# A change to a kernel

A Trainium2 kernel in raw Bass. Each change is traced through the code before it is run; then its result is given, and at the end why.

## The inputs

From the reference program:

~~~python
kernel_name = 'mk_adj_resnorm_d2_adj_r2_380c8d'
~~~

The reference program's inputs, by name, type and shape:

~~~text
x: float32 [2048, 512]
adj: float32 [2048, 2048]
L0_gnn_rel_pair_index: int32 [10000, 2]
L0_gnn_Wq: float32 [512, 512]
L0_gnn_bq: float32 [512]
L0_gnn_Wk: float32 [512, 512]
L0_gnn_bk: float32 [512]
L1_gnn_W_seq: float32 [512, 512]
L1_gnn_a1: float32 [32]
L1_gnn_a2: float32 [32]
L1_gnn_W_out: float32 [512, 512]
L1_gnn_b_out: float32 [512]
~~~

## The kernel

This version passes the check below. Parts that the changes do not touch are left out, as marked.

~~~python
from contextlib import ExitStack
import numpy as np
import concourse.bass as bass
from concourse import mybir
ALU = mybir.AluOpType
ACT = mybir.ActivationFunctionType
X = mybir.AxisListType.X
F32 = mybir.dt.float32
F16 = mybir.dt.float16
BF16 = mybir.dt.bfloat16
I32 = mybir.dt.int32
P = 128
class Stage:
    def __init__(self, sem, steps):
        self.sem, self.n, self.at = sem, len(steps), {s: i for i, s in enumerate(steps)}
    def after(self, turn, step):
        return turn * self.n + (self.at[step] + 1)
def two_layer_graph_attention(nc, x, adj, pairs, Wq, bq, Wk, bk, W_seq, a1, a2, W_out, b_out, out):
    N, D = x.shape
    E = pairs.shape[0]
    NB = N // P
    KT = D // P
    H0, H1 = 8, 16
    D0, D1 = D // H0, D // H1
    HW = D1 + 1
    ROW = H1 * HW
# ... lines 27 to 46 left out
    with ExitStack() as ctx:
        def sb(name, shape, dt=F32):
            return ctx.enter_context(nc.sbuf_tensor(name, shape, dt))
        def sem(name):
            return ctx.enter_context(nc.semaphore(name))
        def part(buf, off, shape, dt=F32):
            n = 1
            for s in shape:
                n *= s
            words = n * (4 if dt in (F32, I32) else 2) // 4
            ap = buf[:, off:off + words]
            if dt != F32:
                ap = ap.bitcast(dt)
            names = " ".join(f"a{i}" for i in range(len(shape)))
            return ap.rearrange(f"p ({names}) -> p {names}", **{f"a{i}": s for i, s in enumerate(shape[:-1])}) \
                if len(shape) > 1 else ap
        adjbuf = sb("adjT", [P, NB * N // 2])
        arenaA = sb("arenaA", [P, NB * ROW])
        arenaB = sb("arenaB", [P, NB * D])
        arenaC = sb("arenaC", [P, NB * D])
        stage = sb("stage", [P, 2 * N])
        halves = sb("halves", [P, N])
        ident = sb("ident", [P, P])
        identh = sb("identh", [P, P], F16)
        ones = sb("ones", [P, P])
        before = sb("before", [P, P])
        nearer = sb("nearer", [P, FEWER], F16)
        lower = sb("lower", [P, 1])
# ... lines 75 to 81 stand in the diff
        prf = sb("prf", [P, T, 2])
        aidx = sb("aidx", [P, T], I32)
        acode = sb("acode", [P, T])
        avals = part(prbuf, 0, [T])
        pos = acode
        gid = sb("gid", [P, 1])
        nval = sb("nval", [P, 4])
        nvali = sb("nvali", [P, 1], I32)
        c8 = sb("c8", [P, 2, 8])
# ... lines 91 to 93 left out
        attv = sb("attv", [P, 3, H0])
# ... lines 95 to 100 left out
        bq_row = part(arenaA, 7664, [D])
        pair_bias = (bq_row, bk_row[:])
# ... lines 103 to 123 left out
        Wa = sb("Wa", [P, KT, 2, H1])
        a12 = sb("a12", [P, 2, D1])
        ps = ctx.enter_context(nc.psum_tensor("ps", [P, 8, 512], F32))
# ... lines 127 to 129 left out
        x_in = part(arenaA, 0, [NB, D])
        WT = part(arenaA, 0, [2, KT, D])
        xso = part(arenaA, 4096, [2, D])
        xsoT = part(arenaA, 5120, [2, KT, P])
        key = part(arenaA, 6144, [N], F16)
        top = part(arenaA, 7168, [2, 64], F16)
        junk = part(arenaA, 7296, [P], F16)
        offdiag = part(arenaA, 7600, [P], F16)
        key0 = part(adjbuf, 13 * 1024, [N], F16)
        top0 = part(adjbuf, 12 * 1024, [2, 64], F16)
        junk0 = part(adjbuf, 12 * 1024 + 64, [P], F16)
        offdiag0 = part(adjbuf, 12 * 1024 + 128, [P], F16)
# ... lines 142 to 148 stand in the diff
        diag2 = part(scores, 0, [2, FEWER])
        both = part(scores, 2 * FEWER, [P])
        dup = part(scores, 4 * FEWER, [FEWER])
        prior = part(scores, 5 * FEWER, [FEWER])
        diag = part(stage, 2176, [H0, FEWER])
        prod8 = part(stage, 2176, [H0, FEWER])
        xsplit = part(arenaB, 0, [2, NB, D], F16)
        x_late = part(arenaB, 0, [NB, D])
        x_soon = part(halves, 0, [4, D])
        Wraw = part(arenaC, 4096, [2, KT, D])
        ax = part(arenaC, 0, [NB, D])
        Wse = part(adjbuf, 14 * 1024, [KT, D])
        wtmp = part(adjbuf, 12 * 1024, [KT, H1, D1])
# ... lines 162 to 180 left out
        c_pr, c_w, c_b = sem("c_pr"), sem("c_w"), sem("c_b")
        c_x = [sem(f"c_x{q}") for q in range(4)]
        c_row = [sem("c_row0"), sem("c_row1")]
        c_av = [sem(f"c_av{k}") for k in range(2)]
        c_we, c_a12 = sem("c_we"), sem("c_a12")
        masks, cleared, idx_made = sem("masks"), sem("cleared"), sem("idx_made")
        high_done, low_done = sem("high_done"), sem("low_done")
        w_turned, w_evac_a = sem("w_turned"), sem("w_evac_a")
        row_cast, row_turned, row_evac, row_listed = (sem(n) for n in ("row_cast", "row_turned", "row_evac", "row_listed"))
# ... lines 190 to 196 stand in the diff
        a_gather, a_scatter = sem("a_gather"), sem("a_scatter")
        m_made, m_store, b_own, b_m = sem("m_made"), sem("m_store"), sem("b_own"), sem("b_m")
        w_made, w_store, c_gather = sem("w_made"), sem("w_store"), sem("c_gather")
        mx_made, e_made = sem("mx_made"), sem("e_made")
        again = [sem(f"again{q}") for q in range(4)]
        scaled, corr_laid, corr_made, summed = sem("scaled"), sem("corr_laid"), sem("corr_made"), sem("summed")
        var_made, root_made, x1_made = sem("var_made"), sem("root_made"), sem("x1_made")
        l1_load, wa_made = sem("l1_load"), sem("wa_made")
        x_turned, x_evac, seq_made, seq_saved, s12_saved = (
            sem(n) for n in ("x_turned", "x_evac", "seq_made", "seq_saved", "s12_saved"))
        s1_turned, s1_saved, s1_store = sem("s1_turned"), sem("s1_saved"), sem("s1_store")
        g_part, g_turned, g_diag, g_all = sem("g_part"), sem("g_turned"), sem("g_diag"), sem("g_all")
        args_made, exps_made = sem("args_made"), sem("exps_made")
        o_load, h_turned, h_evac, z_made, z_neg, z_exp, z_used = (
            sem(n) for n in ("o_load", "h_turned", "h_evac", "z_made", "z_neg", "z_exp", "z_used"))
        last_root, log_made, shift_made, fin_a = (sem(n) for n in ("last_root", "log_made", "shift_made", "fin_a"))
        bias_laid = sem("bias_laid")
# ... lines 214 to 220 stand in the diff
        A_pe = Stage(sem("A_pe"), [f"list{c}" for c in range(NCH)] + ["turn", "qk", "rows", "lead"])
        A_act = Stage(sem("A_act"), ["xT0", "xT1", "k"])
        B_dve = Stage(sem("B_dve"), ["cur", "idx", "hot", "mx", "d", "cap", "S", "one", "rec",
                                     "add", "end"])
        B_pe = Stage(sem("B_pe"), ["sum"])
        B_act = Stage(sem("B_act"), ["exp"])
        C_dve = Stage(sem("C_dve"), ["cur", "curS", "idx", "hot", "sp", "g", "nb", "w", "wx"]
                      + [f"add{b}" for b in range(NB)] + ["end"])
        C_pe = Stage(sem("C_pe"), [f"corr{b}" for b in range(NB)])
        A_pool = Stage(sem("A_pool"), ["first"])
        O1_pool = Stage(sem("O1_pool"), ["first"])
        O2_pool = Stage(sem("O2_pool"), ["first"])
        O1_dve = Stage(sem("O1_dve"), ["cur", "cidx", "end"])
        O2_dve = Stage(sem("O2_dve"), ["cur", "cidx", "blank", "keep", "rec", "end"])
        owner_zero, owner_clear = sem("owner_zero"), sem("owner_clear")
        B_pool = Stage(sem("B_pool"), ["first"])
        C_pool = Stage(sem("C_pool"), ["first"])
        L_dve = Stage(sem("L_dve"), ["seqh", "Fh"] + [f"{k}{j}" for j in range(NB) for k in ("t1_", "t2_", "p_")]
                      + ["rd", "hid", "end"])
        L_pe = Stage(sem("L_pe"), [f"j{j}" for j in range(NB)])
# ... lines 241 to 262 left out
        def how_many(eng):
            eng.wait_ge(nv_made, 1)
# ... lines 265 to 272 left out
        def bank(n, width=512):
            return ps[:, n, 0:width]
# ... lines 275 to 277 left out
        NW = 2 * KT
# ... lines 279 to 283 left out
        def last_half(c):
            return bank((7, 0)[c])[:, c * D // 2:(c + 1) * D // 2]
# ... lines 286 to 289 left out
        rows_of = part(arenaA, 0, [NB, ROW])
        seq = part(arenaA, 0, [NB, H1, HW])
# ... lines 292 to 294 left out
        Wx = part(stage, 0, [KT, 2, HC])
        xT = part(stage, 2304, [2, KT, P])
# ... lines 297 to 307 left out
        bad = sb("bad", [P, 4])
# ... lines 309 to 331 left out
        Wo = part(spare, 0, [KT, D])
        hT = part(spare, 2048, [2, KT, P])
# ... lines 334 to 342 left out
        def _(sp):
# ... lines 344 to 383 left out
            for k in range(KT - 1):
                load_wx(k, l1_load)
            send_row(NB - 1)
            load_wx(KT - 1, l1_load)
# ... lines 388 to 397 left out
            with sp.If(FEWER < count):
# ... lines 399 to 406 left out
                for k in range(KT):
# ... lines 408 to 442 left out
        def _(pool):
            g = nc.gpsimd
            g.memset(ident[:], 0.0).then_inc(masks, 1)
# ... lines 446 to 455 left out
            g.affine_select(out=ident[:], in_=ident[:], compare_op=ALU.not_equal, fill=1.0, base=0,
# ... lines 457 to 462 left out
            g.tensor_copy(identh[:], ident[:]).then_inc(masks, 1)
# ... lines 464 to 468 left out
                if t % GROUP == 0 and group >= 3:
                    pool.wait_ge(ax_made, group - 1)
                g.indirect_dma_start(out=avals[:, t:t + 1], out_offset=None, in_=adj_flat,
                                     in_offset=bass.IndirectOffsetOnAxis(ap=aidx[:, t:t + 1], axis=0)
                                     ).then_inc(c_av[group % 2], 16)
            g.memset(lower[:], 0.0).then_inc(masks, 1)
            pool.wait_ge(masks, 12)
            g.memset(lower[FEWER:P, :], -1.0).then_inc(masks, 1)
            pool.wait_ge(pair_step.sem, pair_step.after(0, "cur"))
# ... lines 478 to 484 stand in the diff
                pool.wait_ge(A_dve.sem, A_dve.after(u, "idx"))
                pass_gate(0, A_pool, "first")
                for w, src in ((0, x), (1, x)):
                    g.indirect_dma_start(out=xso[:, w, :], out_offset=None, in_=src,
                                         in_offset=bass.IndirectOffsetOnAxis(ap=curi[:, w:w + 1], axis=0)
                                         ).then_inc(a_gather, 16)
            def loop_put(u):
                pool.wait_ge(O1_dve.sem, O1_dve.after(u, "cidx"))
                pass_gate(1, O1_pool, "first")
# ... lines 494 to 507 left out
            def loop_c(u):
                pool.wait_ge(C_dve.sem, C_dve.after(u, "idx"))
                pass_gate(3, C_pool, "first")
                g.indirect_dma_start(out=xso[:, 1, :], out_offset=None, in_=x,
# ... lines 512 to 544 left out
        def _(pe):
# ... lines 546 to 555 left out
            def multiply(b, lo, hi):
                if lo == 0 and b < SENT:
                    pe.wait_ge(row_evac, 2 * (b + 1))
                if lo == 0 and b == 0:
                    pe.wait_ge(half_evac, 1)
                if lo == 0 and b >= SENT:
                    pe.wait_ge(row_sent[b % 2], sent(b))
                if lo == 0:
                    if b >= 2:
                        pe.wait_ge(ax_saved, b - 1)
                for j in range(lo, hi):
                    if b == 0:
                        pe.wait_ge(low_done, j + 1)
                    for w in range(2):
                        ins = t.matmul(bank(4 + b % 2), adjT[:, b, j, :], xsplit[:, w, j, :],
                                       start=(j == 0 and w == 0), stop=(j == NB - 1 and w == 1))
                if hi == NB:
                    ins.then_inc(ax_made, 1)
            def turn_weights(lo, hi):
                pe.wait_ge(c_w, 32)
                for g in range(lo, hi):
                    if g >= 2:
                        pe.wait_ge(w_evac_a, g - 1)
                    for n in range(4):
                        ins = t.transpose(bank(6 + g % 2)[:, n * P:(n + 1) * P],
                                          Wraw[:, g // KT, n, (g % KT) * P:(g % KT + 1) * P], ident[:])
                    ins.then_inc(w_turned, 1)
            def pair_offsets():
                pe.wait_ge(pair_step.sem, pair_step.after(0, "tot"))
                pe.wait_ge(w_evac_a, NW)
                t.matmul(ps[:, 6, 0:1], below[:], nval[:, 0:1], start=True, stop=True)
                t.matmul(ps[:, 6, 1:2], ones[:], nval[:, 1:2], start=True, stop=True).then_inc(pair_pe.sem, 1)
            def pair_list():
                pe.wait_ge(pair_step.sem, pair_step.after(0, "hot8"))
# ... lines 590 to 607 stand in the diff
                t.matmul(ps[:, 3, 256:256 + 2 * FEWER], ones[:], diag2.rearrange("p r e -> p (r e)"), start=True,
                         stop=True)
                pe.wait_ge(ue_made, 1)
                t.transpose(ps[:, 1, 0:P], Ue[:], ident[:]).then_inc(pair_pe.sem, 1)
            def pair_rows():
                pe.wait_ge(pair_step.sem, pair_step.after(0, "diag"))
                t.matmul(bank(6), ones[:], diag.rearrange("p r e -> p (r e)"), start=True,
                         stop=True).then_inc(pair_pe.sem, 1)
            def pair_sums():
                pe.wait_ge(pair_step.sem, pair_step.after(0, "akeep"))
                t.matmul(ps[:, 1, 128:137], both[0:FEWER, :], curS[0:FEWER, :], start=True, stop=True).then_inc(pair_pe.sem, 1)
            def pair_scatter():
                pe.wait_ge(pair_step.sem, pair_step.after(0, "vsel"))
                t.matmul(ps[:, 1, 192:240], Ue[0:FEWER, :], vsel[0:FEWER].rearrange("p c b -> p (c b)"), start=True,
                         stop=True).then_inc(pair_pe.sem, 1)
            def pe_sum_flags():
                pe.wait_ge(bad_made, 1)
                t.matmul(ps[:, 3, 64:65], ones[:], bad[:, 3:4], start=True, stop=True).then_inc(pair_pe.sem, 1)
            def count_rows():
# ... lines 627 to 630 left out
                t.matmul(ps[:, 1, 144:160], Up[:], deg[:, 2, :], start=True, stop=True).then_inc(pair_pe.sem, 1)
            Q = NB // 4
            for b in range(2):
                turn_rows(b)
            for q in range(4):
                for b in range(2):
                    multiply(b, q * Q, (q + 1) * Q)
                    if q == 3 and b == 0:
                        turn_rows(2)
            for b in range(2, NB - 2):
                if b == 3:
                    for k in range(4):
                        turn_weights(2 * k, 2 * k + 2)
                        multiply(b, 2 * k, 2 * k + 2)
                else:
                    multiply(b, 0, 2 * Q)
                if 2 < b and b + 1 < SENT:
                    turn_rows(b + 1)
                if b == 13:
                    pair_offsets()
                multiply(b, 2 * Q, 3 * Q)
                if b == 2:
                    turn_rows(3)
                if b == 13:
                    pair_list()
# ... lines 656 to 665 stand in the diff
            multiply(NB - 1, 0, 2)
            pair_sums()
            multiply(NB - 1, 2, 6)
            pair_scatter()
            multiply(NB - 1, 6, 11)
            def loop_a(u):
                D_, M_, S_ = A_dve, A_pe, A_act
                for c in range(NCH):
                    pe.wait_ge(D_.sem, D_.after(u, f"hot{c}"))
# ... lines 675 to 679 left out
                for w in range(2):
                    for k in range(KT):
                        ins = t.transpose(ps[:, 1 + w, k * P:(k + 1) * P], xso[:, w, k * P:(k + 1) * P], ident[:])
                ins.then_inc(M_.sem, 1)
                pe.wait_ge(S_.sem, S_.after(u, "xT1"))
                for w in range(2):
                    for k in range(KT):
                        t.matmul(bank(3 + w), xsoT[:, w, k, :], WT[:, w, k, :], start=(k == 0), stop=False)
                    ins = t.matmul(bank(3 + w), ones[0:1, :], pair_bias[w][0:1, :], start=False, stop=True)
# ... lines 689 to 696 left out
                for b in range(NB):
                    ins = t.matmul(ps[:, 1, b * H0:(b + 1) * H0], wide[:, b * P:(b + 1) * P], attv[:, 1, :],
# ... lines 699 to 706 left out
            def loop_c(u):
                pe.wait_ge(C_dve.sem, C_dve.after(u, "wx"))
                for b in range(NB):
                    if b >= 8:
                        pe.wait_ge(C_dve.sem, C_dve.after(u, f"add{b - 8}"))
                    t.matmul(bank(b % 8), wide[:, b * P:(b + 1) * P], xso[:, 0, :],
                             start=True, stop=True).then_inc(C_pe.sem, 1)
            def pe_many_pairs(count):
# ... lines 715 to 719 left out
                pe.wait_ge(slow_wload, 16 * (KT + 1))
            def correct(b):
# ... lines 722 to 724 left out
                t.matmul(bank(4 + b % 2), wide0[:, b * P:(b + 1) * P], xwh[:, 1, :],
                         start=False, stop=True, skip_group_check=True).then_inc(corr_made, 1)
            def turn_x1(b):
# ... lines 728 to 730 left out
                for k in range(KT):
                    ins = t.transpose(bank(b % 2)[:, k * P:(k + 1) * P], x1[:, b, k * P:(k + 1) * P], ident[:])
                ins.then_inc(x_turned, 1)
            def make_seq(b):
                pe.wait_ge(x_evac, b + 1)
                for s in range(2):
# ... lines 737 to 739 left out
                    for k in range(KT):
                        ins = t.matmul(half_bank(n), xT[:, b % 2, k, :], Wx[:, k, s, :], start=(k == 0),
                                       stop=(k == KT - 1))
# ... lines 743 to 752 left out
            def turn_hidden(b):
                if b >= 2:
                    pe.wait_ge(h_evac, b - 1)
                for k in range(KT):
                    ins = t.transpose(bank(4 + b % 2)[:, k * P:(k + 1) * P], hid[:, b, k * P:(k + 1) * P], ident[:])
                ins.then_inc(h_turned, 1)
            def project(b):
# ... lines 760 to 763 left out
                for k in range(KT):
                    ins = t.matmul(bank(6 + b % 2), hT[:, b % 2, k, :], Wo[:, k, :], start=False, stop=(k == KT - 1),
                                   skip_group_check=True)
                ins.then_inc(z_made, 1)
            def project_half(c):
# ... lines 769 to 771 left out
                for k in range(KT):
                    ins = t.matmul(last_half(c), hT[:, b % 2, k, :], Wo[:, k, c * D // 2:(c + 1) * D // 2], start=False,
                                   stop=(k == KT - 1), skip_group_check=True)
                ins.then_inc(z_made, 1)
            def pe_dense():
                pe.wait_ge(exps_made, 2)
                for k in range(2):
                    if k:
                        pe.wait_ge(s1_saved, 1)
                    for b in range(NB):
                        ins = t.transpose(ps[0:H1, b // 4, (b % 4) * P:(b % 4 + 1) * P], EF[:, k, b, :], ident[:])
# ... lines 783 to 792 left out
            def open_bank(k):
                t.matmul(bank(k), identh[:], iota[:, 0:512], start=True, stop=True).then_inc(opened, 1)
            def keep_busy(n):
                for _ in range(n):
                    t.matmul(bank(2), identh[:], iota[:, 0:512], start=True, stop=True)
            def pe_first_norm():
# ... lines 799 to 802 left out
                pe.wait_ge(l1_load, 16 * KT)
# ... lines 804 to 817 left out
                t.transpose(ps[0:H1, 6, 0:P], gm[:, 0, :], ident[:]).then_inc(g_turned, 1)
# ... lines 819 to 824 left out
            def pe_second_layer():
                misfit = misfits(pe)
                with pe.If(misfit < 1):
                    for b in range(NB):
# ... lines 829 to 838 left out
                        for k in range(1, GE):
                            pe.wait_ge(e_mul, weighed(b, k))
                            for c in range(2):
                                ins = t.matmul(bank(2 * (b % 2) + c, HALF), ehot[:, b % 2, k - 1, :],
# ... lines 843 to 853 left out
                with pe.If(0 < misfit):
                    pe_dense()
                    pe.wait_ge(L_dve.sem, L_dve.n * H1)
                    open_bank(6)
                    open_bank(7)
                    for b in range(NB):
                        turn_hidden(b)
                        project(b)
            count = how_many(pe)
# ... lines 863 to 870 stand in the diff
                multiply(NB - 1, 11, NB)
                pe_sum_flags()
                pe_many_pairs(count)
                pe.wait_ge(pairs_ready, 1)
                correct(0)
                pe_first_norm()
                pe_second_layer()
        @block.scalar
        def _(act):
# ... lines 880 to 896 left out
            def save_ax(b):
                act.wait_ge(ax_made, b + 1)
                s.copy(ax[:, b, :], bank(4 + b % 2)).then_inc(ax_saved, 1)
# ... lines 900 to 914 left out
            def block_step(b):
                if b + 1 < NB:
                    cast_row(b + 1)
                if b < SENT:
                    save_turned(b)
                if b > 3:
                    save_ax(b - 2)
                if b == 3:
                    for g in range(NW):
                        act.wait_ge(w_turned, g + 1)
                        s.copy(WT[:, g // KT, g % KT, :], bank(6 + g % 2)).then_inc(w_evac_a, 1)
# ... lines 926 to 933 stand in the diff
                act.wait_ge(pair_step.sem, pair_step.after(0, "mx8"))
                s.activation(pe8[:, 3, :], pe8[:, 2, :], ACT.Exp).then_inc(ex8_made, 1)
                s.activation(pe8[:, 4, :], pe8[:, 0, :], ACT.Exp, scale=-1.0).then_inc(ex8_made, 1)
                s.activation(pe8[:, 5, :], pe8[:, 0, :], ACT.Exp, scale=-1.0, bias=bias[:, 0:1]).then_inc(ex8_made, 1)
                s.activation(gate[:, 4:5], bias[:, 1:2], ACT.Sqrt)
                save_ax(NB - 2)
            for b in range(3, NB - 1):
                block_step(b)
            def loop_a(u):
                act.wait_ge(A_pe.sem, A_pe.after(u, "turn"))
                for w in range(2):
                    s.copy(xsoT[:, w].rearrange("p k e -> p (k e)"), bank(1 + w)).then_inc(A_act.sem, 1)
                act.wait_ge(A_pe.sem, A_pe.after(u, "qk"))
                s.copy(ksbm, bank(4)).then_inc(A_act.sem, 1)
            def loop_b(u):
                act.wait_ge(B_dve.sem, B_dve.after(u, "cap"))
                s.activation(attv[:, 1, :], attv[:, 0, :], ACT.Exp).then_inc(B_act.sem, 1)
            def act_many_pairs(count):
# ... lines 952 to 958 left out
                act.wait_ge(slow_wload, 16 * (KT + 1))
            def scale_x(b):
# ... lines 961 to 965 left out
                s.activation(bank(4 + b % 2), x_again(b), ACT.Identity,
# ... lines 967 to 970 left out
            def save_xT(b):
# ... lines 972 to 974 left out
                s.copy(xT[:, b % 2].rearrange("p k e -> p (k e)"), bank(b % 2)).then_inc(x_evac, 1)
# ... lines 976 to 989 left out
            def copy_turned(b):
# ... lines 991 to 993 left out
                s.copy(hT[:, b % 2].rearrange("p k e -> p (k e)"), bank(4 + b % 2)).then_inc(h_evac, 1)
            def lay_bias(b):
# ... lines 996 to 1000 left out
                s.copy(bank(6 + b % 2), bo).then_inc(bias_laid, 1)
            def elu_part(b, measured=0):
# ... lines 1003 to 1007 left out
                s.activation(zt[:, b % 2, :], bank(6 + b % 2), ACT.Relu, scale=-1.0).then_inc(z_neg, 1)
# ... lines 1009 to 1016 left out
            def elu_half(c):
                b, cols = NB - 1, slice(c * D // 2, (c + 1) * D // 2)
                act.wait_ge(z_made, NB + c)
                act.wait_ge(z_used, b - 1)
                s.activation(zt[:, b % 2, cols], last_half(c), ACT.Relu, scale=-1.0).then_inc(z_neg, 1)
                act.wait_ge(z_neg, NB + c)
                s.activation(ze[:, b % 2, cols], zt[:, b % 2, cols], ACT.Exp, scale=-1.0).then_inc(z_exp, 1)
# ... lines 1024 to 1148 left out
        def _(dve):
# ... lines 1150 to 1152 left out
            def link(ins):
                links[0] += 1
                ins.then_inc(link_d, 1)
                dve.wait_ge(link_d, links[0])
# ... lines 1157 to 1166 left out
            def list_keys(b, key=key, top=top, offdiag=offdiag):
                dve.wait_ge(row_cast, b + 1)
                link(v.tensor_tensor(key, iota[:], arowh[:, b % 2, :], ALU.mult))
                if b == 0:
                    dve.wait_ge(row_turned, 1)
                    v.tensor_copy(adjT[:, 0, 0:8, :], turn_banks(0)[:, 0:8, :]).then_inc(half_evac, 1)
                own = key[:, b * P:(b + 1) * P]
                link(v.tensor_tensor(own, own, offdiag, ALU.mult))
                for k in range(4):
                    v.max(top[:, 0, 8 * k:8 * k + 8], key[:, k * SEG:(k + 1) * SEG])
            def list_rest(b, key=key, top=top):
                for k in range(4, 8):
                    ins = v.max(top[:, 0, 8 * k:8 * k + 8], key[:, k * SEG:(k + 1) * SEG])
                link(ins)
            def list_top(b, top=top, junk=junk):
                v.tensor_reduce(over[:, b:b + 1], top[:, 0].rearrange("p (s k) -> p s k", k=8)[:, :, 7], X, ALU.max)
                link(v.max(ek[:, b, 0:8], top[:, 0]))
                link(v.match_replace(top[:, 1], ek[:, b, 0:8], top[:, 0], 0.0))
                v.max(ek[:, b, 8:16], top[:, 1])
                v.tensor_tensor_reduce(junk, arowh[:, b % 2, b * P:(b + 1) * P], identh[:], 1.0, 0.0,
                                       ALU.mult, ALU.add, deg[:, 1, b:b + 1]).then_inc(row_listed, 1)
            def listing(b):
                list_keys(b)
                list_rest(b)
                list_top(b)
            def score_weights(step):
                k = step // 2
                if step % 2 == 0:
                    link(v.tensor_tensor(wtmp.rearrange("p k h d -> p (k h) d"),
                                         Wse.rearrange("p k (h d) -> p (k h) d", h=H1),
                                         a12[:, k, :].unsqueeze(1).to_broadcast([P, KT * H1, D1]), ALU.mult))
                else:
                    v.tensor_reduce(Wa[:, :, k, :], wtmp, X, ALU.add).then_inc(wa_made, 1)
            def count_pairs():
# ... lines 1201 to 1204 left out
                v.tensor_reduce(nval[:, 0:1], avals[:], X, ALU.add)
# ... lines 1206 to 1215 left out
            def place_pairs():
                dve.wait_ge(pair_pe.sem, pair_pe.after(0, "off"))
                link(v.tensor_copy(nval[:, 2:3], ps[:, 6, 0:1]))
                v.tensor_scalar_min(nvali[:], ps[:, 6, 1:2], float(T * P)).then_inc(nv_made, 1)
# ... lines 1220 to 1224 left out
            def fetch_pairs():
                dve.wait_ge(pair_pe.sem, pair_pe.after(0, "list"))
# ... lines 1227 to 1237 left out
                v.tensor_tensor(diag2, ident[:, 0:FEWER].unsqueeze(1).to_broadcast([P, 2, FEWER]),
                                rowsrc[:, 0:2].unsqueeze(2).to_broadcast([P, 2, FEWER]),
                                ALU.mult).then_inc(pair_step.sem, 1)
            def match_pairs():
                dve.wait_ge(pair_pe.sem, pair_pe.after(0, "rows2"))
                v.tensor_scalar(both.rearrange("p (c e) -> p c e", c=2), R2[:, 0:1, :].to_broadcast([P, 2, FEWER]),
                                cur[:, 0:1], None, ALU.is_equal)
                link(v.scalar_tensor_tensor(dup, R2[:, 1, :], rowsrc[:, 1:2], nearer[:], ALU.is_equal, ALU.mult))
                link(v.tensor_tensor(prior, both[:, 0:FEWER], nearer[:], ALU.mult))
                v.tensor_reduce(tmp[:, 0:1], dup, X, ALU.max)
                link(v.tensor_reduce(tmp[:, 1:2], prior, X, ALU.max))
                link(v.tensor_scalar(tmp[:, 3:5], tmp[:, 0:2], -1.0, 1.0, ALU.mult, ALU.add))
                v.tensor_tensor(curS[:, H0:H0 + 1], tmp[:, 3:4], tmp[:, 2:3], ALU.mult)
                v.tensor_scalar_mul(tmp[:, 12:13], tmp[:, 2:3], float(D0) ** -0.5)
                link(v.tensor_tensor(lead3[:, 0:1], tmp[:, 4:5], tmp[:, 2:3], ALU.mult))
            def attend():
# ... lines 1254 to 1263 stand in the diff
                                       ALU.mult).then_inc(pair_step.sem, 1)
                v.tensor_scalar_mul(cur[:, 2:2 + H0], attv[:, 0, :], float(D0) ** -0.5)
                v.tensor_scalar(wide0, iota[:], cur[:, 0:1], 1.0, ALU.subtract, ALU.is_equal)
            def weigh_pairs():
                dve.wait_ge(pair_pe.sem, pair_pe.after(0, "rows"))
                link(v.tensor_tensor(prod8, R8, both[:, 0:FEWER].unsqueeze(1).to_broadcast([P, H0, FEWER]), ALU.mult))
                link(v.tensor_reduce(mg[:], prod8, X, ALU.max))
                link(v.tensor_scalar(pe8[:, 0, :], mg[:], tmp[:, 12:13], SELF, ALU.mult, ALU.max))
                link(v.tensor_tensor(pe8[:, 1, :], cur[:, 2:10], pe8[:, 0, :], ALU.subtract))
                v.tensor_scalar_min(pe8[:, 2, :], pe8[:, 1, :], 0.0).then_inc(pair_step.sem, 1)
                dve.wait_ge(pair_pe.sem, pair_pe.after(0, "cnt"))
                link(v.tensor_tensor(pe1[:], ps[:, 1, 144:160], bsel[:], ALU.mult))
                v.tensor_reduce(tmp[:, 5:6], pe1[:], X, ALU.add)
# ... lines 1277 to 1283 left out
            def share_pairs():
                dve.wait_ge(ex8_made, 3)
                dve.wait_ge(pair_pe.sem, pair_pe.after(0, "sums"))
# ... lines 1287 to 1292 left out
                link(v.tensor_reduce(tmp[:, 7:10], pe8[:, 0:3, :], X, ALU.add))
# ... lines 1294 to 1298 left out
            def correction():
                dve.wait_ge(masks, 13)
                link(v.tensor_scalar(xwh[:, 0, :], xso[:, 1, :], mg[:, 0:1], lower[:], ALU.mult, ALU.mult))
                v.scalar_tensor_tensor(xwh[:, 1, :], xso[:, 1, :], mg[:, 0:1], xwh[:, 0, :], ALU.mult,
                                       ALU.add).then_inc(corr_laid, 1)
            def measure():
                dve.wait_ge(pair_pe.sem, pair_pe.after(0, "cnt"))
                v.tensor_scalar_min(ek[:, :, 16], ps[:, 3, 0:NB], 2048.0)
                v.tensor_scalar_add(eend[:, 0, :], ps[:, 3, 0:NB], 0.5)
                v.tensor_reduce(bad[:, 0:1], over[:], X, ALU.max)
                v.tensor_reduce(bad[:, 1:2], deg[:, 2, :], X, ALU.max)
                v.tensor_reduce(bad[:, 2:3], ps[:, 3, NB:2 * NB], X, ALU.max)
            def judge():
                v.tensor_tensor(eend[:, 1, :], eend[:, 0, :], mv[:, :, 0], ALU.add)
                v.tensor_scalar(bad[:, 0:1], bad[:, 0:1], 0.0, None, ALU.is_gt)
                v.tensor_scalar(bad[:, 1:2], bad[:, 1:2], 16.0, None, ALU.is_gt)
                link(v.tensor_scalar(bad[:, 2:3], bad[:, 2:3], float(KE * P), None, ALU.is_gt))
                v.tensor_reduce(bad[:, 3:4], bad[:, 0:3], X, ALU.add).then_inc(bad_made, 1)
            def weigh_rows():
                dve.wait_ge(pair_pe.sem, pair_pe.after(0, "scat"))
                sums = ps[:, 1, 192:240].rearrange("p (c b) -> p c b", c=3)
                link(v.tensor_scalar(tmp[:], sums[:, 0, :], -1.0, 1.0, ALU.mult, ALU.add))
                link(v.tensor_tensor(lone[:], lone[:], tmp[:].unsqueeze(1).to_broadcast([P, 2, NB]), ALU.mult))
                v.tensor_tensor(nbw[:], lone[:, 0, :], sums[:, 1, :], ALU.add)
                link(v.tensor_tensor(selfw[:, 0, :], lone[:, 1, :], sums[:, 2, :], ALU.add))
# ... lines 1324 to 1326 left out
            def raise_flag():
                dve.wait_ge(pair_pe.sem, pair_pe.after(0, "bad"))
                v.tensor_copy(badi[:], ps[:, 3, 64:65]).then_inc(flag_made, 1)
# ... lines 1330 to 1333 left out
            list_keys(0, key0, top0, offdiag0)
            for b in range(NB):
                low(b)
                if b == 3:
                    list_rest(0, key0, top0)
                if b == 7:
                    list_top(0, top0, junk0)
            dve.wait_ge(low_done, NB)
            link(v.tensor_scalar(offdiag, identh[:], -1.0, 1.0, ALU.mult, ALU.add))
            for b in range(1, NB - 3):
                listing(b)
                if 4 <= b < 8:
                    if b == 4:
                        dve.wait_ge(row_listed, 1)
                        dve.wait_ge(c_we, 16)
# ... lines 1349 to 1360 stand in the diff
                attend()
                weigh_pairs()
                measure()
                share_pairs()
                weigh_rows()
                correction()
                judge()
            def all_listed():
                v.tensor_scalar_add(ek[:, :, 17], rowid[:, 0:1].to_broadcast([P, NB]), 1.0)
# ... lines 1370 to 1374 left out
            def at(rows, u):
                return rows[:, bass.ds(u, 1), :]
            def as_slot(tile):
                return tile[:].unsqueeze(1)
            def loop_a(u):
# ... lines 1380 to 1382 left out
                for c in range(NCH):
                    n = min(CH, T - c * CH)
                    if c >= 2:
                        dve.wait_ge(A_pe.sem, A_pe.after(u, f"list{c - 2}"))
# ... lines 1387 to 1390 left out
                dve.wait_ge(A_pe.sem, A_pe.after(u, f"list{NCH - 1}"))
# ... lines 1392 to 1395 left out
                v.tensor_tensor(prodm, bank(3), ksbm, ALU.mult).then_inc(S.sem, 1)
                own("prod")
                v.tensor_reduce(attv[:, 0, :], prodm.rearrange("p (h d) -> p h d", h=H0), X, ALU.add).then_inc(S.sem, 1)
                own("red")
                v.tensor_scalar_mul(cur[:, 2:2 + H0], attv[:, 0, :], float(D0) ** -0.5).then_inc(S.sem, 1)
# ... lines 1401 to 1404 left out
                v.tensor_tensor(diagm, ident[:].unsqueeze(1).to_broadcast([P, 10, P]),
                                rowsrc[:].unsqueeze(2).to_broadcast([P, 10, P]), ALU.mult).then_inc(S.sem, 1)
                dve.wait_ge(A_pe.sem, A_pe.after(u, "rows"))
# ... lines 1408 to 1412 left out
                v.tensor_reduce(tmp[:, 0:1], e2, X, ALU.max).then_inc(S.sem, 1)
# ... lines 1414 to 1432 left out
                v.tensor_reduce(tmp[:, 5:6], prior, X, ALU.max).then_inc(S.sem, 1)
# ... lines 1434 to 1438 left out
                v.tensor_reduce(mg[:], prod8m, X, ALU.max).then_inc(S.sem, 1)
                v.tensor_scalar(wide, iota[:], cur[:, 0:1], 1.0, ALU.subtract, ALU.is_equal).then_inc(S.sem, 1)
                own("max")
                v.tensor_scalar(attv[:, 1, :], mg[:], tmp[:, 6:7], None, ALU.mult).then_inc(S.sem, 1)
# ... lines 1443 to 1477 left out
            def loop_b(u):
# ... lines 1479 to 1490 left out
                v.tensor_tensor(attv[:, 2, :], cur[:, 2:10], mg[:], ALU.subtract).then_inc(S.sem, 1)
                own("d")
                v.tensor_scalar_min(attv[:, 0, :], attv[:, 2, :], 0.0).then_inc(S.sem, 1)
                dve.wait_ge(B_act.sem, B_act.after(u, "exp"))
                v.tensor_scalar(curS[:, 0:H0], attv[:, 1, :], cur[:, 10:11], None, ALU.mult).then_inc(S.sem, 1)
# ... lines 1496 to 1503 left out
            def loop_c(u):
# ... lines 1505 to 1514 left out
                v.tensor_tensor(attv[:, 0, :], curS[:, 0:H0], tg[:, 0:H0], ALU.mult).then_inc(S.sem, 1)
                own("sp")
                v.tensor_reduce(wv[:, 0:1], attv[:, 0, :], X, ALU.add).then_inc(S.sem, 1)
# ... lines 1518 to 1521 left out
                v.tensor_scalar(xso[:, 0, :], xso[:, 1, :], wv[:, 2:3], None, ALU.mult).then_inc(S.sem, 1)
                for b in range(NB):
                    dve.wait_ge(C_pe.sem, C_pe.after(u, f"corr{b}"))
                    v.tensor_tensor(ax[:, b, :], ax[:, b, :], bank(b % 8), ALU.add).then_inc(S.sem, 1)
                own(f"add{NB - 1}")
                v.memset(wv[:, 3:4], 0.0).then_inc(S.sem, 1)
            def many_pairs(count):
# ... lines 1529 to 1543 left out
                dve.wait_ge(l1_load, 16 * KT)
# ... lines 1545 to 1561 left out
                v.tensor_reduce(tab[:, :, H0:H0 + 1], rt[:, 3], X, ALU.add).then_inc(w_made, 1)
                tie(v.tensor_tensor(rt[:, 0], rt[:, 2], tab[:, :, 0:H0], ALU.mult))
                dve.wait_ge(w_made, 1)
                tie(v.tensor_reduce(selfw[:, 0, :], rt[:, 0], X, ALU.add))
                tie(v.tensor_tensor(selfw[:, 1, :], tab[:, :, H0], deg[:, 1, :], ALU.mult))
                tie(v.tensor_tensor(selfw[:, 0, :], selfw[:, 0, :], selfw[:, 1, :], ALU.subtract))
                tie(v.tensor_scalar_add(selfw[:, 1, :], selfw[:, 0, :], 1.0))
                for b in range(NB):
                    ins = v.tensor_scalar(ax[:, b, :], ax[:, b, :], tab[:, b, H0:H0 + 1], None, ALU.mult)
                tie(ins)
                every_tile(dve, loop_c, count)
                v.memset(nbw[:], 1.0)
                v.memset(xwh, 0.0)
                v.memset(wide0, 0.0).then_inc(slow_done, 1)
# ... lines 1576 to 1583 stand in the diff
                    v.scalar_tensor_tensor(ax[:, b, :], ax[:, b, :], nbw[:, b:b + 1], bank(4 + b % 2),
                                           ALU.mult, ALU.add).then_inc(summed, 1)
                    dve.wait_ge(summed, b + 1)
                    measure_rows(b)
                def measure_rows(b, link=link):
                    link(v.bn_stats(stats[:, b, :], x1[:, b, :]))
                    v.bn_aggr(mv[:, b, :], stats[:, b, :]).then_inc(var_made, 1)
                def norm_rows(b):
                    dve.wait_ge(root_made, b + 1)
# ... lines 1593 to 1606 left out
                def pick_edges(c, link):
# ... lines 1608 to 1611 left out
                                                     sp_[:, q * KE:(q + 1) * KE, 16], ALU.add, ALU.subtract)
                    link(ins)
                    link(v.tensor_tensor(pick[:, 0], kiota.unsqueeze(1).to_broadcast([P, 4 * KE, 16]),
                                         spot[:, 0].unsqueeze(2).to_broadcast([P, 4 * KE, 16]), ALU.is_equal))
                    link(v.tensor_tensor(pick[:, 1], pick[:, 0], sp_[:, :, 0:16], ALU.mult))
                    link(v.tensor_reduce(spot[:, 1], pick[:, 1], X, ALU.add))
                    v.tensor_scalar(eidx[:, c * 4 * KE:(c + 1) * 4 * KE], spot[:, 1], -1.0, 0.0, ALU.add, ALU.max)
                    lots = sp_.rearrange("p (q k) c -> p q k c", q=4)
                    v.tensor_tensor(s1e[:, 4 * c:4 * c + 4, H1:].rearrange("p q (k h) -> p q k h", k=KE),
# ... lines 1621 to 1626 stand in the diff
                v.tensor_scalar(lacks[:], deg[:, 2, :], 0.5, NONE, ALU.is_lt, ALU.mult)
                for b in range(NB):
                    if b >= 2:
                        save_scores(b - 2)
                    if b + 1 < NB:
                        norm_rows(b + 1)
                    make_key_span(b)
                    if b + 2 < NB:
                        sum_rows(b + 2)
# ... lines 1636 to 1639 left out
                def add_elu(b, link=None):
                    dve.wait_ge(z_exp, b + 1)
                    v.scalar_tensor_tensor(zt2[:, b % 2, :], bank(6 + b % 2), 0.0, ze[:, b % 2, :], ALU.max, ALU.add).then_inc(z_sum, 1)
# ... lines 1643 to 1648 left out
                def add_half(c, link):
                    b, cols = NB - 1, slice(c * D // 2, (c + 1) * D // 2)
                    dve.wait_ge(z_exp, NB + c)
                    v.scalar_tensor_tensor(zt2[:, b % 2, cols], last_half(c), 0.0, ze[:, b % 2, cols], ALU.max, ALU.add).then_inc(z_sum, 1)
                    dve.wait_ge(z_sum, NB + c)
                    v.scalar_tensor_tensor(x1[:, b, cols], zt2[:, b % 2, cols], -1.0, x1[:, b, cols], ALU.add,
# ... lines 1655 to 1657 left out
                    link(v.bn_stats(stats[:, b - c, :], x1[:, b, cols]))
                dve.wait_ge(s12_saved, 2 * NB)
                v.tensor_reduce(gm[:, 0, :], s2.rearrange("p b h -> p h b"), X, ALU.max).then_inc(g_part, 1)
                v.tensor_copy(s1e[:, :, 0:H1], s1).then_inc(mxe_made, 1)
                dve.wait_ge(g_turned, 1)
                link(v.tensor_reduce(gm[0:H1, 2, 0:1], ps[0:H1, 6, 0:P], X, ALU.max))
                v.tensor_scalar(gm[0:H1, 1, :], ident[0:H1, 0:H1], gm[0:H1, 2, 0:1], None, ALU.mult).then_inc(g_diag, 1)
# ... lines 1665 to 1674 left out
                def sums(b):
                    k = 2 * (b % 2)
                    return ps[:, k:k + 2, 0:HALF].rearrange("p c (h e) -> p c h e", h=8)
                def heads(rows):
                    return rows.rearrange("p (c h) e -> p c h e", c=2)
                def own_share(b):
# ... lines 1681 to 1684 left out
                    v.tensor_tensor(sums(b), heads(seq[:, b]),
                                    heads(selfp[:, b].unsqueeze(2)).to_broadcast([P, 2, 8, HW]), ALU.mult).then_inc(own_laid, 1)
                def add_nearest(b):
                    dve.wait_ge(own_laid, b + 1)
                    dve.wait_ge(e_mul, weighed(b, 0))
                    v.tensor_tensor(sums(b), sums(b), heads(G[:, b % GR, 0:H1]), ALU.add).then_inc(e_own, 1)
                def finish(b):
                    dve.wait_ge(e_agg, b + 1)
                    v.reciprocal(sden[:, b % 2].rearrange("p (c h) -> p c h", c=2), sums(b)[:, :, :, D1]).then_inc(e_rec, 1)
                    dve.wait_ge(e_rec, b + 1)
                    v.tensor_tensor(heads(hid[:, b, :].rearrange("p (h d) -> p h d", h=H1)), sums(b)[:, :, :, 0:D1],
# ... lines 1696 to 1706 left out
                def largest(c):
                    rows = "p b (k h) -> p b k h"
                    some = mxe[:, 4 * c:4 * c + 4, H1:].rearrange(rows, k=KE)
                    v.tensor_tensor(some, s1e[:, 4 * c:4 * c + 4, H1:].rearrange(rows, k=KE),
# ... lines 1711 to 1856 left out
            with dve.If(FEWER < count):
                last_rows()
                raise_flag()
# ... lines 1860 to 1882 left out
~~~

## The check

Each version is built for the chip and then run in the instruction-level simulator with its race detector on. The run must end, and the outputs must be finite and agree with the reference within bounds. A version can fail by a data race, a semaphore race, a deadlock, NaN or inf, wrong values, a read of memory that it has not written, or a refusal by the build. The simulator fills memory that was never written with NaN and refuses most reads of bytes that still belong to an earlier tile.

## Change 1, to the kernel above

~~~diff
--- before.py
+++ after.py
@@ -75,7 +75,6 @@
         below = sb("below", [P, P])
         iota = sb("iota", [P, N], F16)
         rowid = sb("rowid", [P, NB])
-        filler = sb("filler", [P, 256])
         scores = sb("scores", [P, 2 * NB * 2 * H1])
         prbuf = sb("pr", [P, 2 * T])
         pr = part(prbuf, 0, [T, 2], I32)
@@ -142,7 +141,7 @@
         over = sb("over", [P, NB])
         scan = part(arenaA, 7376, [2, T])
         qsb = part(arenaA, 5120, [D])
-        prod = part(arenaA, 5632, [D])
+        prod = part(arenaA, 4096, [D])
         ohot8 = part(scores, 0, [8, P], F16)
         wide0 = part(arenaA, 6144, [N], F16)
         xwh = part(scores, NB * 2 * H1, [2, D], F16)
@@ -190,7 +189,8 @@
         row_sent = [sem("row_sent0"), sem("row_sent1")]
         ax_made, ax_saved, half_evac = sem("ax_made"), sem("ax_saved"), sem("half_evac")
         link_d = sem("link_d")
-        nv_made, c_so, so_evac = sem("nv_made"), sem("c_so"), sem("so_evac")
+        nv_made, so_evac = sem("nv_made"), sem("so_evac")
+        c_so = [sem("c_subject"), sem("c_object")]
         ue_made, u_saved, ex8_made = sem("ue_made"), sem("u_saved"), sem("ex8_made")
         fast_done, pairs_ready = sem("fast_done"), sem("pairs_ready")
         slow_link, slow_done, slow_wload = sem("slow_link"), sem("slow_done"), sem("slow_wload")
@@ -214,7 +214,8 @@
         fin, stored = sem("fin"), sem("stored")
         NCH = -(-T // CH)
         pair_step = Stage(sem("pair_step"), ["tot", "hot8", "cur", "diag2", "diag", "mx8", "akeep", "vsel"])
-        pair_pe = Stage(sem("pair_pe"), ["off", "list", "rows2", "turn", "q", "k", "rows", "cnt", "sums", "scat", "bad"])
+        pair_pe = Stage(sem("pair_pe"), ["off", "list", "rows2", "turn0", "q", "turn1", "k0", "k1", "rows", "cnt", "sums", "scat",
+                                      "bad"])
         A_dve = Stage(sem("A_dve"), [f"hot{c}" for c in range(NCH)] + ["shift", "so", "idx", "prod", "red", "att",
                       "src", "attp", "diag", "eqs", "both", "any", "first", "keep", "code", "far", "mask", "back",
                       "gidc", "same", "prior", "one", "lead", "mul", "max", "wide", "put", "mrow", "rec", "gid", "end"])
@@ -478,7 +479,7 @@
             for w in range(2):
                 g.indirect_dma_start(out=xso[:, w, :], out_offset=None, in_=x,
                                      in_offset=bass.IndirectOffsetOnAxis(ap=curi[:, w:w + 1], axis=0)
-                                     ).then_inc(c_so, 16)
+                                     ).then_inc(c_so[w], 16)
             def pass_gate(k, stage, step):
                 g.tensor_tensor(gate[:, k:k + 1], ones[:, 0:1], ones[:, 1:2], ALU.mult).then_inc(stage.sem, 1)
             def loop_a(u):
@@ -590,18 +591,23 @@
                 for k in range(8):
                     ins = t.matmul(ps[:, 7, 0:2], ohot8[:, k, :], rhs8[:, k, :], start=(k == 0), stop=(k == 7))
                 ins.then_inc(pair_pe.sem, 1)
-            def pair_turn():
-                pe.wait_ge(c_so, 32)
-                for w in range(2):
-                    for k in range(KT):
-                        ins = t.transpose(bank(6 + w)[:, k * P:(k + 1) * P], xso[:, w, k * P:(k + 1) * P], ident[:])
+            def pair_turn(w):
+                pe.wait_ge(c_so[w], 16)
+                for k in range(KT):
+                    ins = t.transpose(bank(6 + w)[:, k * P:(k + 1) * P], xso[:, w, k * P:(k + 1) * P], ident[:])
                 ins.then_inc(pair_pe.sem, 1)
-            def pair_qk():
-                for w in range(2):
-                    pe.wait_ge(so_evac, w + 1)
-                    for k in range(KT):
-                        ins = t.matmul(bank(2 * w), xsoT[:, w, k, :], WT[:, w, k, :], start=(k == 0), stop=(k == KT - 1))
-                    ins.then_inc(pair_pe.sem, 1)
+            def pair_q():
+                pe.wait_ge(so_evac, 1)
+                for k in range(KT):
+                    ins = t.matmul(bank(0), xsoT[:, 0, k, :], WT[:, 0, k, :], start=(k == 0), stop=(k == KT - 1))
+                ins.then_inc(pair_pe.sem, 1)
+            def pair_k(c):
+                pe.wait_ge(so_evac, 2)
+                cols = slice(c * D // 2, (c + 1) * D // 2)
+                for k in range(KT):
+                    ins = t.matmul(bank((2, 7)[c], D // 2), xsoT[:, 1, k, :], WT[:, 1, k, cols], start=(k == 0),
+                                   stop=(k == KT - 1))
+                ins.then_inc(pair_pe.sem, 1)
             def pair_places():
                 pe.wait_ge(row_evac, 2 * SENT)
                 pe.wait_ge(pair_step.sem, pair_step.after(0, "diag2"))
@@ -656,10 +662,15 @@
                 multiply(b, 3 * Q, NB)
             multiply(NB - 2, 0, Q)
             pair_places()
-            pair_turn()
             multiply(NB - 2, Q, Q + 2)
-            pair_qk()
-            multiply(NB - 2, Q + 2, 12)
+            pair_turn(0)
+            multiply(NB - 2, Q + 2, Q + 4)
+            pair_q()
+            pair_turn(1)
+            multiply(NB - 2, Q + 4, Q + 6)
+            for c in range(2):
+                pair_k(c)
+            multiply(NB - 2, Q + 6, 12)
             pair_rows()
             multiply(NB - 2, 12, NB)
             count_rows()
@@ -863,8 +874,9 @@
             with pe.If(count < FEWER + 1):
                 pe.wait_ge(fast_done, 1)
                 correct(0)
-                multiply(NB - 1, 11, NB)
+                multiply(NB - 1, 11, 13)
                 pe_sum_flags()
+                multiply(NB - 1, 13, NB)
                 pe_first_norm()
                 pe_second_layer()
             with pe.If(FEWER < count):
@@ -926,8 +938,8 @@
                 if b == 14:
                     act.wait_ge(pair_pe.sem, pair_pe.after(0, "rows2"))
                     s.copy(Up[:], ps[:, 1, 0:P]).then_inc(u_saved, 1)
-                    act.wait_ge(pair_pe.sem, pair_pe.after(0, "turn"))
                     for w in range(2):
+                        act.wait_ge(pair_pe.sem, pair_pe.after(0, f"turn{w}"))
                         s.copy(xsoT[:, w].rearrange("p k e -> p (k e)"), bank(6 + w)).then_inc(so_evac, 1)
             def last_rows():
                 block_step(NB - 1)
@@ -1254,10 +1266,12 @@
                 dve.wait_ge(c_b, 32)
                 dve.wait_ge(pair_pe.sem, pair_pe.after(0, "q"))
                 v.tensor_tensor(qsb, bank(0), pair_bias[0], ALU.add)
-                dve.wait_ge(pair_pe.sem, pair_pe.after(0, "k"))
-                link(v.tensor_tensor(prod, bank(2), pair_bias[1], ALU.add))
-                link(v.tensor_tensor(prod, prod, qsb, ALU.mult))
-                link(v.tensor_reduce(attv[:, 0, :], prod.rearrange("p (h d) -> p h d", h=H0), X, ALU.add))
+                for c in range(2):
+                    cols, hs = slice(c * D // 2, (c + 1) * D // 2), slice(c * H0 // 2, (c + 1) * H0 // 2)
+                    dve.wait_ge(pair_pe.sem, pair_pe.after(0, f"k{c}"))
+                    link(v.tensor_tensor(prod[:, cols], bank((2, 7)[c], D // 2), pair_bias[1][:, cols], ALU.add))
+                    link(v.tensor_tensor(prod[:, cols], prod[:, cols], qsb[:, cols], ALU.mult))
+                    link(v.tensor_reduce(attv[:, 0, hs], prod[:, cols].rearrange("p (h d) -> p h d", h=H0 // 2), X, ALU.add))
                 dve.wait_ge(row_cast, NB)
                 v.scalar_tensor_tensor(diag, attv[:, 0, :].unsqueeze(2).to_broadcast([P, H0, FEWER]), 0.0,
                                        ident[:, 0:FEWER].unsqueeze(1).to_broadcast([P, H0, FEWER]), ALU.max,
@@ -1349,12 +1363,14 @@
                         dve.wait_ge(c_a12, 32)
                     score_weights(b - 4)
             listing(NB - 3)
+            listing(NB - 2)
+            list_keys(NB - 1)
             count_pairs()
             place_pairs()
             fetch_pairs()
-            listing(NB - 2)
+            list_rest(NB - 1)
+            list_top(NB - 1)
             match_pairs()
-            listing(NB - 1)
             def last_rows():
                 all_listed()
                 lone_rows()
@@ -1576,8 +1592,6 @@
                 dve.wait_ge(slow_done, 1)
             def rest(fast):
                 v.tensor_copy(Wx[:, :, :, D // 2:HC], Wa[:]).then_inc(pairs_ready, 1)
-                if fast:
-                    raise_flag()
                 def sum_rows(b):
                     dve.wait_ge(corr_made, b + 1)
                     dve.wait_ge(ax_saved, b + 1)
@@ -1621,6 +1635,8 @@
                                     lots[:, :, :, 18:18 + H1], lots[:, :, :, 18 + H1:KW], ALU.add)
                     v.tensor_copy(erow[:, c * 4 * KE:(c + 1) * 4 * KE], sp_[:, :, 17]).then_inc(edges_made, 1)
                 sum_rows(0)
+                if fast:
+                    raise_flag()
                 norm_rows(0)
                 sum_rows(1)
                 v.tensor_scalar(near[:], ek[:, :, 0], -1.0, 0.0, ALU.add, ALU.max)
~~~

### Trace

1. Hunks in order.
 - `filler` is removed from SBUF.
 - `prod` moves from arenaA word 5632 to 4096.
 - `c_so` becomes two semaphores.
 - `pair_pe` steps become turn0, q, turn1, k0, k1 in place of turn, q, k.
 - The Pool gathers increment `c_so[w]`.
 - PE `pair_turn`/`pair_qk` split: banks 6, 7, 0, 2, and now 7 for k1.
 - The PE schedule for row 14 is re-cut.
 - On the fast path `pe_sum_flags` (bank 3) sits between j=13 pieces of row 15.
 - ACT waits on turn0 and turn1 separately.
 - `attend` works in two halves.
 - DVE does `listing(14)` and `list_keys(15)` before the pair count, and the rest of row 15 after fetching.
 - `raise_flag` on the fast path moves behind `sum_rows(0)`.

2. Sizes. `key` is N F16 at words 6144 to 7168 and `top` follows at 7168, so N=2048 and NB=16, Q=4. `bq_row` at 7664 with D=512 ends at 8176; KT=4. `WT` occupies 0 to 4096, `xso` 4096 to 5120, `xsoT` 5120 to 6144.

3. `pair_pe` counts. PE issues off 1, list 2, rows2 3 (the Ue transpose), turn0 4, q 5, turn1 6, k0 7, k1 8, rows 9, cnt 10, sums 11, scat 12, bad 13. The schedule calls `pair_places`, `pair_turn(0)`, `pair_q`, `pair_turn(1)`, `pair_k` twice, `pair_rows`, `count_rows`, `pair_sums`, `pair_scatter`, `pe_sum_flags`. This agrees with the Stage list; every increment is from PE, in program order.

4. Multiply coverage. Row 14: 0-4, 4-6, 6-8, 8-10, 10-12, 12-16. Row 15 fast: 0-2, 2-6, 6-11, 11-13, 13-16. No j is lost; `ax_made` rises once, at `hi == NB`.

5. `prod` at 4096 to 4608 is exactly `xso[:, 0]`. Is that row still needed? PE reads it in `pair_turn(0)`; DVE writes `prod` after waiting for k0 (7), past turn0 (4). The correction reads `xso[:, 1, :]`, 4608 to 5120, untouched. The slow-path gathers rewrite xso only after `A_dve` "idx", later on DVE. The move is also needed: at k0, PE still reads `xsoT[:, 1]` (5632 to 6144) for k1, where the old `prod` lay. `qsb` at 5120 to 5632 covers `xsoT[:, 0]`, read before that write by the q matmuls, which the wait for q (5) covers. No overlap remains.

6. Bank 7 for k1. Earlier contents: `ps[:, 7, 0:2]`, read in `fetch_pairs` territory before diag2, which `pair_places` awaits; then the turn of w=1, read by ACT, whose copy raises `so_evac` to 2. `pair_k` opens with `pe.wait_ge(so_evac, 2)`, so writing bank 7 is ordered. DVE reads bank 7 after k1. While DVE reads bank 2 after k0, PE writes bank 7: separate banks, so no collision of the kind the Trainium skill's PSUM page describes. While DVE reads bank 0, PE writes 7 and then 2, and 4 for the product. Later PE writes to 6 or 7 come behind `pair_rows`, which waits for "diag", issued after both halves. Closed.

7. ACT and PE handshake. PE turn0 fills bank 6; ACT waits 4, copies, `so_evac`=1; PE q waits 1; turn1 writes bank 7; ACT waits 6, copies, 2. ACT reaches this after `save_ax(12)`, which needs `ax_made` 13, already made by row 12. No cycle. Each `c_so[w]` receives 16 from one gather, and PE waits 16 on each, which is the full completion the DMA page demands.

8. `attend` halves. c=0 covers columns 0-256, heads 0-4; c=1 covers 256-512, heads 4-8; 256 splits as 4 heads of 64. The tensor_tensor takes one PSUM and one SBUF input, legal. Each step is linked, and the wait for the first linked add comes after the unlinked `qsb` write. That write is on the same FIFO engine, with an intervening DVE op and a semaphore before the multiply reads it. Closed.

9. DVE reorder, deadlock question. `list_keys(15)` waits `row_cast` 16, before DVE issues "tot"; PE stalls in `pair_offsets` in the middle of row 13. Does ACT's `cast_row(15)` need PE beyond that point? It opens `block_step(14)`, after `block_step(13)`, whose `save_ax(11)` needs `ax_made` 12, made before row 13. If `save_turned(13)` runs, its turn was issued by PE at b=12. The body of `cast_row` is left out; its slot is that of row 13, whose listing `listing(13)` precedes. PE's `pair_offsets` then gets "tot" and continues. `listing(14)` needs only `row_cast` 15, from `block_step(13)`. No cycle in the printed lines.

10. Do pair steps between `list_keys(15)` and `list_rest(15)` overwrite key or top? `scan` begins at 7376, above `junk` (7296 to 7360) and `top` (7168 to 7232). `ohot8`, `diag2`, `both` lie in `scores`. `wide0`, which shares 6144 with `key`, is written only in `attend`, after `list_top(15)`. `arowh` slot 1 has no later cast, as there is no row 16. The `v.max` results are unlinked across the gap, but `list_rest`'s link on the later max finishes after them on the in-order engine. Closed.

11. `match_pairs` is now after all of row 15. It reads R2, bank 3 from column 256. The next bank-3 writer shown, `count_rows`, follows `pair_rows`, which waits for "diag", after the match. Fine.

12. `pe_sum_flags` earlier. It waits `bad_made` from `judge`, at the end of `last_rows`. Does DVE there need row 15's product? The waits printed are pair_pe up to "scat", `ex8_made`, `row_cast`; ACT's `save_ax(14)` follows ex8. None needs `ax_made` 16. The matmul starts in bank 3 while bank 5 holds the open group of row 15; the cleared bits are bank 3's only, so the sum survives.

13. `raise_flag` later. DVE runs `sum_rows(0)`, waiting `corr_made` 1 (issued on PE before these multiplies) and `ax_saved` 1. Then it waits "bad" 13, already independent of DVE. Could PE overwrite bank 3 before the flag is read? `make_seq(0)` waits `x_evac` 1, which needs a turned x1 row from `norm_rows(0)`, issued after `raise_flag` on DVE. The opening lines of `pe_first_norm` are left out. `misfits` readers come in the second layer. `judge` has read `mv` before `sum_rows(0)` rewrites it.

14. Removed `filler` has no remaining printed user; `c_so` takes one extra semaphore.

15. Weighing: no fault was met. The riskiest new access is k1 into bank 7 right behind the turned object rows, closed by `pe.wait_ge(so_evac, 2)`; next is `prod` over `xso[:, 0]`, closed by the wait for k0. Residual doubt lies in left-out lines around `cast_row` and `pe_first_norm`. The forecast is a pass.

Verdict before the run: it passes the check (chance of passing: 83 in 100).

### Result

The version passed the check. It also gave the right result on a Trainium2 chip.

## Why change 1 passed

A near version failed with a data race:

~~~text
RaceCondition: Single-core race (core 0)
WRITE(arenaA) without proper synchronization with prior op READ(arenaA) which is PE instruction #705, but this WRITE is only synchronized with PE instructions through #704.
Prior Instruction I-1787 :  PE Matmult wait:S[so_evac]>=2 out=[dt.float32@ps_set+3584:[[4096, 128], [1, 256]]] in=[dt.float32@arenaA_set+2304:[[8448, 128], [1, 256]], dt.float32@arenaA_set+5632:[[8448, 128], [1, 128]]] start_tensor_calc=True stop_tensor_calc=False tile_size=(128, 128) tile_position=(0, 0) 
[cut]
~~~

From that version to this one:

~~~diff
--- before.py
+++ after.py
@@ -142,5 +142,5 @@
         scan = part(arenaA, 7376, [2, T])
         qsb = part(arenaA, 5120, [D])
-        prod = part(arenaA, 5632, [D])
+        prod = part(arenaA, 4096, [D])
         ohot8 = part(scores, 0, [8, P], F16)
         wide0 = part(arenaA, 6144, [N], F16)
~~~

The easiest place to break was `prod`. The split of the k product lets DVE write its first half while PE still multiplies the second. `attend` waits only for `f"k{c}"`, and at c=0 that covers the k0 matmuls, while `pair_k(1)` reads `xsoT[:, 1, k, :]`, words 5632 to 6144 of arenaA. `prod = part(arenaA, 4096, [D])` keeps DVE off those words. Words 4096 to 4608 are `xso[:, 0]`, last read there by `pair_turn(0)`, which precedes k0 on PE, so the same wait covers them.

The near version kept `prod` at 5632. The message names as prior read a PE Matmult waiting on `so_evac`>=2, with output at `ps_set+3584` (bank 7, 256 wide) and operands at 2304 (`WT[:, 1, 0]`, second half of the columns) and 5632 (`xsoT[:, 1, 0]`). That is the first k1 matmul, #705. The write was synchronized only through #704, as the k0 wait gives. The part of the message shown does not print the writing instruction. The repair moves only `prod`, and the write was synchronized only through k0, so it is a c=0 write of `prod[:, cols]`, words 5632 to 5888; the add is the first of these.

The deciding rule comes from the message and the code: a write by one engine needs a wait that covers another engine's earlier read of the same bytes. The old kernel waited for "k", after all k matmuls, before touching `prod`.

The trace in hindsight. The forecast was right, and step 5 decided it: it named "where the old `prod` lay" as still being read for k1, which is the near version's race.

Step 11 is false in "The next bank-3 writer shown, `count_rows`": its printed matmul writes `ps[:, 1, 144:160]`; the next bank-3 write printed on the fast path is `ps[:, 3, 64:65]` in `pe_sum_flags`. A bank-3 write in `count_rows` would be in left-out lines, and the place of R2 is inferred too. Step 10 is false in "is written only in `attend`": `many_pairs` also writes it with `v.memset(wide0, 0.0)`, though that too comes after `list_top(15)`. The list of printed waits in step 12 leaves out `c_b` and `masks`.

Steps 9 and 13 rested on left-out lines of `cast_row`, `turn_x1` and the start of `pe_first_norm`. The pass settles those doubts for the simulator, and the right result on the chip supports them there.

To carry over. When one product is split so that its consumer starts after the first half, check every scratch buffer the consumer writes against the operands that the second half still reads, because the earlier wait covers only the first half's reads.
